# A change to a kernel

A Trainium2 kernel in Tile for eight cores. Each change is traced through the code before it is run; then its result is given, and at the end why.

## The inputs

From the reference program:

~~~python
kernel_name = 'mk_adj_ffn_d1_adj_r2_e09bed'
~~~

The reference program's inputs, by name, type and shape, before any split over the cores:

~~~text
x: bfloat16 [128, 128, 256]
adj: bfloat16 [128, 128]
L0_gnn_Wq: bfloat16 [256, 256]
L0_gnn_bq: bfloat16 [256]
L0_gnn_Wk: bfloat16 [256, 256]
L0_gnn_bk: bfloat16 [256]
L0_gnn_Wv: bfloat16 [256, 256]
L0_gnn_bv: bfloat16 [256]
L0_gnn_Wo: bfloat16 [256, 256]
L0_gnn_bo: bfloat16 [256]
L0_ffn_Wg: bfloat16 [256, 8]
L0_ffn_bg: bfloat16 [8]
L0_ffn_W1: bfloat16 [8, 256, 384]
L0_ffn_b1: bfloat16 [8, 384]
L0_ffn_W2: bfloat16 [8, 384, 256]
L0_ffn_b2: bfloat16 [8, 256]
~~~

## The kernel

This version passes the check below. Parts that the changes do not touch are left out, as marked.

~~~python
import numpy as np
import concourse.bass as bass
from concourse import mybir
from concourse.replica_groups import get_cc_xor_peer_info
BF = mybir.dt.bfloat16
HF = mybir.dt.float16
F32 = mybir.dt.float32
I32 = mybir.dt.int32
U32 = mybir.dt.uint32
ALU = mybir.AluOpType
AF = mybir.ActivationFunctionType
AX = mybir.AxisListType
NB, D, NE, HID = 16, 256, 8, 384
SCALE = float(1.0 / np.sqrt(32.0))
DEN_SCALE = 2.0 ** -14
SEGS = [(0, 10), (10, 16)]
NSEG = len(SEGS)
CAPS = [(b - a) * 128 for a, b in SEGS]
BS = 128
W = D + 4
BIG = 1 << 20
NBLKS = [(2 * 128 * (b - a) - NE) // BS + NE for a, b in SEGS]
NBLK = max(NBLKS)
SEG_OF = [s for s, (a, b) in enumerate(SEGS) for _ in range(a, b)]
CHUNKS = [[(t, t + 2) for t in range(a, b, 2)] for a, b in SEGS]
CHUNK_OF = [(t - t % 2, t - t % 2 + 2) for t in range(NB)]
CLAMPED = "every table entry is clamped on the vector engine to the range given here"
FLAGGED = "the flag is 128 less a sum of 128 zeros and ones"
ROWS = [NE * c + 256 for c in CAPS]
def input_shard_spec():
    return {"x": (("core_a", "core_b", "hbm"), None, None)}
def kernel(tc, ins, outs):
# ... lines 33 to 36 left out
    with contextlib.ExitStack() as st:
        st.enter_context(nc.allow_low_precision(reason="integer-valued indices and counts"))
        cst = st.enter_context(tc.sbuf_pool(name="cst", bufs=1))
        wk = st.enter_context(tc.sbuf_pool(name="wk", bufs=2))
        fk = st.enter_context(tc.sbuf_pool(name="fk", bufs=3))
        ast = st.enter_context(contextlib.ExitStack())
        pa = ast.enter_context(tc.psum_pool(name="pa", bufs=1))
        pn = pa.tile([128, 512], F32, name="pn")
        pxp = pa.tile([128, 2, D], F32, name="pxp")
        ptp = pa.tile([128, 512], HF, name="ptp")
        prr = pn[:, 320:512]
        ast2 = st.enter_context(contextlib.ExitStack())
        pas = ast2.enter_context(tc.psum_pool(name="pas", bufs=1))
        pq = pas.tile([128, 512], F32, name="pq")
        psc = [pas.tile([128, 2, 2, 128], F32, name=f"psc{r}") for r in range(4)]
        x_sb = cst.tile([128, NB, D], BF, name="x_sb")
        wq = cst.tile([128, 2, D], BF, name="wq")
        wkk = cst.tile([128, 2, D], BF, name="wkk")
        wv = cst.tile([128, 2, D], BF, name="wv")
        wo = cst.tile([128, 2, D], BF, name="wo")
        wg = cst.tile([128, 2, NE], BF, name="wg")
        w1 = cst.tile([128, NE * 2 * HID], BF, name="w1")
        w2 = cst.tile([128, NE * 3 * D], BF, name="w2")
        adj = cst.tile([128, 128], BF, name="adj")
        brow = cst.tile([8, 128], BF, name="brow")
        b1r = cst.tile([NE, HID], BF, name="b1r")
        bo_row = cst.tile([1, D], BF, name="bo_row")
        bg_row = cst.tile([128, NE], BF, name="bg_row")
# ... lines 65 to 82 left out
        b2all = cst.tile([128, NE * D], BF, name="b2all")
        zt = cst.tile([128, 2 * W], HF, name="zt")
        nc.vector.memset(zt[:].bitcast(F32), 0.0)
        ztv = zt[:].bitcast(I32).rearrange("p (a w) -> p a w", a=2)
        xn2a = cst.tile([128, NB, W], HF, name="xn2a")
        xn2i = xn2a[:].bitcast(I32)
        xg = [nc.dram_tensor(f"xg{s}", (ROWS[s], W), HF) for s in range(NSEG)]
        yg = [nc.dram_tensor(f"yg{s}", (2 * CAPS[s], D), HF) for s in range(NSEG)]
        def clear(s):
            k = ROWS[s] // 256
            for k0 in range(0, k, 8):
                k1 = min(k, k0 + 8)
                nc.sync.dma_start(out=xg[s][256 * k0:256 * k1, :].rearrange("(k p a) d -> p k (a d)", p=128, a=2),
                                  in_=zt[:].unsqueeze(1).to_broadcast([128, k1 - k0, 2 * W]))
        def late_loads(dep):
            nc.gpsimd.tensor_copy(w1[:, 0:1], dep)
            nc.gpsimd.tensor_copy(w2[:, 0:1], dep)
            nc.gpsimd.tensor_copy(b2all[:, 0:1], dep)
            index_columns()
            clear(0)
            nc.sync.dma_start(out=w1[:].rearrange("p (e c n) -> p e c n", e=NE, c=2), in_=g("ffn_W1").rearrange("e (c p) n -> p e c n", p=128))
            nc.sync.dma_start(out=w2[:].rearrange("p (e c n) -> p e c n", e=NE, c=3), in_=g("ffn_W2").rearrange("e (c p) n -> p e c n", p=128))
            nc.sync.dma_start(out=b2all[:], in_=g("ffn_b2").rearrange("(o e) n -> o (e n)", o=1).to_broadcast([128, NE * D]))
            clear(1)
        idh = cst.tile([128, 128], HF, name="idh")
        idb = cst.tile([128, 128], BF, name="idb")
# ... lines 109 to 112 left out
        mhalf = cst.tile([128, 4], F32, name="mhalf")
        nc.gpsimd.memset(mhalf[:], -0.5)
        row1 = cst.tile([128, 128], HF, name="row1")
        nc.gpsimd.memset(row1[:], 0.0)
        nc.gpsimd.memset(row1[0:1, :], 1.0)
        bo_f = cst.tile([128, D], HF, name="bo_f")
        nc.gpsimd.memset(bo_f[:], 0.0)
        mb = cst.tile([128, 128], BF, name="mb")
        big = 1e9 / SCALE
        nc.vector.tensor_scalar(out=mb[:], in0=adj[:], scalar1=big, scalar2=-big, op0=ALU.mult, op1=ALU.add)
        ones_h = cst.tile([128, 128], HF, name="ones_h")
        nc.gpsimd.memset(ones_h[:], 1.0)
        tri = cst.tile([128, 128], HF, name="tri")
        nc.gpsimd.affine_select(out=tri[:], in_=ones_h[:], pattern=[[1, 128]], compare_op=ALU.is_gt,
                                fill=0.0, base=0, channel_multiplier=-1)
        iota_e = cst.tile([128, NE], F32, name="iota_e")
        iota_i = cst.tile([128, 64], I32, name="iota_i")
        nc.gpsimd.iota(iota_i[:, 0:NE], pattern=[[1, NE]], base=0, channel_multiplier=0)
        nc.vector.tensor_copy(iota_e[:], iota_i[:, 0:NE])
        iota_b = cst.tile([128, NBLK], F32, name="iota_b")
        nc.gpsimd.iota(iota_i[:, 8:8 + NBLK], pattern=[[1, NBLK]], base=0, channel_multiplier=0)
        nc.vector.tensor_copy(iota_b[:], iota_i[:, 8:8 + NBLK])
        iota_p = cst.tile([128, 1], F32, name="iota_p")
# ... lines 136 to 138 left out
        for sg in range(NSEG):
            ebase = cst.tile([128, NE], F32, name=f"ebase{sg}")
            nc.vector.tensor_scalar(out=ebase[:], in0=iota_e[:], scalar1=float(CAPS[sg]), scalar2=None, op0=ALU.mult)
            ebases.append(ebase)
        b256 = cst.tile([128, NBLK], F32, name="b256")
        nc.vector.tensor_scalar(out=b256[:], in0=iota_b[:], scalar1=float(BS), scalar2=None, op0=ALU.mult)
        i256 = cst.tile([128, max(CAPS) // BS], F32, name="i256")
        nc.vector.tensor_scalar(out=i256[:], in0=iota_b[:, 0:max(CAPS) // BS], scalar1=float(BS), scalar2=None, op0=ALU.mult)
        le8 = cst.tile([128, NE, NE], F32, name="le8")
        nc.vector.tensor_tensor(out=le8[:], in0=iota_e[:].unsqueeze(1).to_broadcast([128, NE, NE]),
                                in1=iota_e[:].unsqueeze(2).to_broadcast([128, NE, NE]), op=ALU.is_le)
        bT = cst.tile([128, 8], F32, name="bT")
# ... lines 151 to 153 left out
        bvT = cst.tile([128, 2], BF, name="bvT")
# ... lines 155 to 159 left out
        def index_columns():
            nc.gpsimd.memset(ztv[:, :, 0:1], BIG)
            nc.gpsimd.memset(ztv[:, :, W // 2 - 1:W // 2], BIG)
            for sg, (a, b) in enumerate(SEGS):
                for k, col in ((1, 0), (0, W // 2 - 1)):
                    nc.gpsimd.iota(xn2i[:, a:b, col:col + 1], pattern=[[128, b - a], [0, 1]], base=k * CAPS[sg], channel_multiplier=1)
        x1 = cst.tile([128, NB, D], F32, name="x1")
        oh = cst.tile([128, NB, 2, NE], HF, name="oh")
        posi = cst.tile([128, NB, 2], I32, name="posi")
        gt = cst.tile([128, NB, 2], F32, name="gt")
        mvall = cst.tile([128, NB, 2], F32, name="mvall")
        mxs = cst.tile([128, NB, 8], F32, name="mxs")
        xn = cst.tile([128, NB, D], HF, name="xn")
        v = cst.tile([128, 8, 8, 33], HF, name="v")
        nc.gpsimd.memset(v[:, :, :, 32:33], DEN_SCALE)
        def rstd(mv, n, nm):
            rs = wk.tile([128, n], F32, name="rs" + nm)
            ve = wk.tile([128, n], F32, name="ve" + nm)
            nc.vector.tensor_scalar(out=ve[:], in0=mv[:, :, 1], scalar1=1e-5, scalar2=None, op0=ALU.add)
            nc.gpsimd.tensor_tensor(out=rs[:], in0=ve[:], in1=mhalf[:, 0:n], op=ALU.pow)
            return rs
        mv1, rs1 = {}, {}
        def run(*gs):
            gs = list(gs)
            while gs:
                for x in list(gs):
                    if next(x, 0) == 0:
                        gs.remove(x)
        def seq(*gs):
            for x in gs:
                yield from x
        def ln1_stats(n):
            q, j = n // 4, n % 4
            if j == 0:
                mv1[q] = wk.tile([128, 4, 2], F32, name="mva", bufs=3)
            stt = wk.tile([128, 6], F32, name="stta", bufs=4)
            nc.vector.bn_stats(out=stt[:], in_=x_sb[:, n, :])
            yield 1
            nc.vector.bn_aggr(out=mv1[q][:, j, :], in_=stt[:])
        def ln1_fin(q):
            rs1[q] = rstd(mv1[q], 4, "a")
        def ln1_apply(q):
            for j in range(4):
                nc.vector.tensor_scalar(out=xn[:, 4 * q + j, :], in0=x_sb[:, 4 * q + j, :], scalar1=mv1[q][:, j, 0:1],
                                        scalar2=rs1[q][:, j:j + 1], op0=ALU.subtract, op1=ALU.mult)
                yield 1
        qkv = {}
        def qkv_group(q, bk=None):
            xnT = wk.tile([128, 2, 512], HF, name="xnT")
            qT = wk.tile([128, 2, 512], HF, name="qT")
            kT = wk.tile([128, 2, 512], HF, name="kT")
            qkv[q] = (qT, kT)
            bk = bk or [pq[:]] * 6
            def tr(c):
                for j in range(4):
                    nc.tensor.transpose(ptp[:, 128 * j:128 * j + 128], xn[:, 4 * q + j, 128 * c:128 * c + 128], idh[:])
                nc.vector.tensor_copy(xnT[:, c, :], ptp[:])
            def proj_qk(w, dst, b0, c):
                po = bk[b0 + c]
                for k in range(2):
                    nc.tensor.matmul(po, w[:, k, 128 * c:128 * c + 128], xnT[:, k, :], start=(k == 0), stop=(k == 1))
                nc.scalar.activation(dst[:, c, :], po, AF.Identity, bias=bT[:, b0 + c:b0 + c + 1])
            def proj_v(jj):
                po = bk[4 + jj]
                for j in range(2):
                    for k in range(2):
                        nc.tensor.matmul(po[:, D * j:D * j + D], xnT[:, k, 128 * (2 * jj + j):128 * (2 * jj + j) + 128], wv[:, k, :],
                                         start=(k == 0), stop=(k == 1))
                vs = 4 * (q % 2) + 2 * jj
                nc.scalar.copy(v[:, vs:vs + 2, :, 0:32], po.rearrange("p (j h d) -> p j h d", j=2, h=8))
# ... lines 230 to 232 left out
        def scores(u):
# ... lines 234 to 238 left out
            E_ = wk.tile([128, 4, 2, 2, 128], BF, name="E_")
# ... lines 240 to 251 left out
        def attnv_mm(u, b):
            E_ = Es[u]
            for c in range(2):
                for r in range(4):
                    h = 4 * c + r
                    nc.tensor.matmul(nm[:, h, :], E_[:, r, b, c, :], v[:, (2 * u + b) % 8, h, :], start=True, stop=True)
        def attnv_n(u, b):
            if b == 0:
                ans[u] = wk.tile([128, 2, 8, 32], HF, name="an")
            rec = wk.tile([128, 8], F32, name="rec")
            nc.vector.reciprocal(rec[:], nm[:, :, 32])
            nc.vector.scalar_tensor_tensor(out=ans[u][:, b], in0=nm[:, :, 0:32], scalar=DEN_SCALE,
                                           in1=rec[:].unsqueeze(2).to_broadcast([128, 8, 32]), op0=ALU.mult, op1=ALU.mult)
        mv2s, xn2s, rss, aTs = {}, {}, {}, {}
        tpj = ptp[:].rearrange("p (j c n) -> p j c n", j=2, c=2)
        def proj_t(u):
            an = ans[u]
            for j in range(2):
                for c in range(2):
                    nc.tensor.transpose(tpj[:, j, c, :], an[:, j, 4 * c:4 * c + 4, :].rearrange("p h d -> p (h d)"), idh[:])
        def proj_e(u):
            aT = wk.tile([128, 2, 2, 128], HF, name="aT")
            nc.vector.tensor_copy(aT[:], tpj)
            aTs[u] = aT
        def proj_x(u):
            nc.tensor.matmul(pxp[:], idb[:], x_sb[:, 2 * u:2 * u + 2, :], start=True, stop=False, skip_group_check=True)
            nc.tensor.matmul(pxp[:], row1[:], bo_f[:].unsqueeze(1).to_broadcast([128, 2, D]), start=False, stop=False, skip_group_check=True)
        def proj_o(u):
            aT = aTs.pop(u)
            for j in range(2):
                for c in range(2):
                    nc.tensor.matmul(pxp[:, j, :], aT[:, j, c, :], wo[:, c, :], start=False, stop=(j == 1 and c == 1), skip_group_check=True)
            nc.scalar.copy(x1[:, 2 * u:2 * u + 2, :], pxp[:])
        def ln2_stats(u):
            mv = mvall[:, 2 * u:2 * u + 2, :]
            mv2s[u] = mv
            stt = wk.tile([128, 2, 6], F32, name="sttb")
            for j in range(2):
                nc.vector.bn_stats(out=stt[:, j, :], in_=x1[:, 2 * u + j, :])
                yield 1
            for j in range(2):
                nc.vector.bn_aggr(out=mv[:, j, :], in_=stt[:, j, :])
                yield 1
            rss[u] = rstd(mv, 2, "b")
        def ln2_apply(u):
            mv, rs = mv2s.pop(u), rss.pop(u)
            xn2 = xn2a[:, 2 * u:2 * u + 2, 2:2 + D]
            for j in range(2):
                nc.vector.tensor_scalar(out=xn2[:, j, :], in0=x1[:, 2 * u + j, :], scalar1=mv[:, j, 0:1],
                                        scalar2=rs[:, j:j + 1], op0=ALU.subtract, op1=ALU.mult)
            xn2s[u] = xn2
        def route_t(u):
            xn2 = xn2s[u]
            tp = ptp[:].rearrange("p (c j n) -> p c j n", c=2, j=2)
            for c in range(2):
                for j in range(2):
                    nc.tensor.transpose(tp[:, c, j, :], xn2[:, j, 128 * c:128 * c + 128], idh[:])
        def route_e(u):
            xn2T = wk.tile([128, 2, 256], HF, name="xn2T")
            nc.vector.tensor_copy(xn2T[:], ptp[:].rearrange("p (c n) -> p c n", c=2))
            xn2s[u, "T"] = xn2T
        def route_r(u):
            xn2T = xn2s.pop((u, "T"))
            rp = pxp[:, 0, 0:16].rearrange("p (j e) -> p j e", j=2)
            for j in range(2):
                for c in range(2):
                    nc.tensor.matmul(rp[:, j, :], xn2T[:, c, 128 * j:128 * j + 128], wg[:, c, :],
                                     start=(c == 0), stop=(c == 1), skip_group_check=True)
        acc_prev = [None]
        As = {}
        def route_top(u):
            t = 2 * u
            rp = pxp[:, 0, 0:16].rearrange("p (j e) -> p j e", j=2)
            s = wk.tile([128, 2, NE], F32, name="s")
            nc.vector.tensor_tensor(out=s[:], in0=rp, in1=bg_row[:].unsqueeze(1).to_broadcast([128, 2, NE]), op=ALU.add)
            yield 1
            ix = wk.tile([128, 2, 8], U32, name="ix")
# ... lines 329 to 334 left out
            ixf = wk.tile([128, 2, 2], F32, name="ixf")
# ... lines 336 to 340 left out
            A = wk.tile([128, 2, NE], HF, name="A")
            nc.vector.tensor_tensor(out=A[:], in0=oh[:, t:t + 2, 0, :], in1=oh[:, t:t + 2, 1, :], op=ALU.add)
            As[u] = A
        def route_rank(u):
            t = 2 * u
            A = As.pop(u)
            rk = prr[:, 0:16].rearrange("p (j e) -> p j e", j=2)
            first = t == SEGS[SEG_OF[t]][0]
            for j in range(2):
                nc.tensor.matmul(rk[:, j, :], tri[:], A[:, j, :], start=True, stop=(first and j == 0), skip_group_check=True)
                if not first:
                    nc.tensor.matmul(rk[:, j, :], ones_h[:], acc_prev[0][:], start=False, stop=(j == 0), skip_group_check=True)
                if j == 1:
                    nc.tensor.matmul(rk[:, j, :], ones_h[:], A[:, 0, :], start=False, stop=True, skip_group_check=True)
            acc = wk.tile([128, NE], HF, name="acc", bufs=3)
            nc.vector.tensor_tensor(out=acc[:], in0=A[:, 0, :], in1=A[:, 1, :], op=ALU.add)
            if not first:
                nc.vector.tensor_tensor(out=acc[:], in0=acc[:], in1=acc_prev[0][:], op=ALU.add)
            acc_prev[0] = acc
        def route_pos(u):
            t = 2 * u
            rk = prr[:, 0:16].rearrange("p (j e) -> p j e", j=2)
            rkb = wk.tile([128, 2, NE], F32, name="rkb")
            nc.vector.tensor_tensor(out=rkb[:], in0=rk, in1=ebases[SEG_OF[t]][:].unsqueeze(1).to_broadcast([128, 2, NE]), op=ALU.add)
            yield 1
            tmp = wk.tile([128, 2, 2, NE], F32, name="tmp")
            nc.vector.tensor_tensor(out=tmp[:], in0=oh[:, t:t + 2], in1=rkb[:].unsqueeze(2).to_broadcast([128, 2, 2, NE]), op=ALU.mult)
            yield 1
            nc.vector.tensor_reduce(out=posi[:, t:t + 2, :], in_=tmp[:], axis=AX.X, op=ALU.add)
        def scatter(u, j):
            t = 2 * u
            seg = SEG_OF[t]
            for k, c0 in ((0, 2), (1, 0)):
                inst = nc.gpsimd.indirect_dma_start(
                    out=xg[seg][:, :], out_offset=bass.IndirectOffsetOnAxis(ap=posi[:, t + j, k:k + 1], axis=0),
                    in_=xn2a[:, t + j, c0:c0 + D + 2], in_offset=None, element_offset=c0)
                tc.declare_no_dep(inst.ins, group=f"sc{seg}", reason="scatters write distinct rows")
                tc.add_to_no_dep_group(f"sc{seg}", inst.ins)
        def gates(seg):
            a, b = SEGS[seg]
            TPS = b - a
            d12 = wk.tile([128, TPS], F32, name=f"d12{seg}", bufs=1)
            nc.vector.tensor_tensor(out=d12[:], in0=mxs[:, a:b, 1], in1=mxs[:, a:b, 0], op=ALU.subtract)
            ge = wk.tile([128, TPS], F32, name=f"ge{seg}", bufs=1)
            nc.scalar.activation(ge[:], d12[:], AF.Exp)
            gp = wk.tile([128, TPS], F32, name=f"gp{seg}", bufs=1)
            nc.vector.tensor_scalar(out=gp[:], in0=ge[:], scalar1=1.0, scalar2=None, op0=ALU.add)
            nc.vector.reciprocal(gt[:, a:b, 0], gp[:])
            nc.vector.tensor_tensor(out=gt[:, a:b, 1], in0=gt[:, a:b, 0], in1=ge[:], op=ALU.mult)
        def table(seg, tabs):
            cp = prr[:, 32:40]
            nc.tensor.matmul(cp, ones_h[:], acc_prev[0][:], start=True, stop=True, skip_group_check=True)
            n256, NBLK, CAP = CAPS[seg] // BS, NBLKS[seg], CAPS[seg]
            gtm = wk.tile([128, NE, n256], F32, name=f"gtm{seg}", bufs=1)
            nc.vector.tensor_tensor(out=gtm[:], in0=cp.unsqueeze(2).to_broadcast([128, NE, n256]),
                                    in1=i256[:, 0:n256].unsqueeze(1).to_broadcast([128, NE, n256]), op=ALU.is_gt)
            nbk = wk.tile([128, NE], F32, name="nbk")
            nc.vector.tensor_reduce(out=nbk[:], in_=gtm[:], axis=AX.X, op=ALU.add)
            lm = wk.tile([128, NE, NE], F32, name="lm")
            nc.vector.tensor_tensor(out=lm[:], in0=le8[:], in1=nbk[:].unsqueeze(1).to_broadcast([128, NE, NE]), op=ALU.mult)
            ends = wk.tile([128, NE], F32, name="ends")
            nc.vector.tensor_reduce(out=ends[:], in_=lm[:], axis=AX.X, op=ALU.add)
            geb = wk.tile([128, NBLK, NE], F32, name=f"geb{seg}", bufs=1)
            nc.vector.tensor_tensor(out=geb[:], in0=iota_b[:, 0:NBLK].unsqueeze(2).to_broadcast([128, NBLK, NE]),
                                    in1=ends[:].unsqueeze(1).to_broadcast([128, NBLK, NE]), op=ALU.is_ge)
            ebk = wk.tile([128, NBLK], F32, name=f"ebk{seg}", bufs=1)
            nc.vector.tensor_reduce(out=ebk[:], in_=geb[:], axis=AX.X, op=ALU.add)
            voff = wk.tile([128, NE], F32, name="voff")
            nc.vector.tensor_scalar(out=voff[:], in0=nbk[:], scalar1=-float(BS), scalar2=float(CAP), op0=ALU.mult, op1=ALU.add)
            nc.vector.tensor_tensor(out=geb[:], in0=geb[:], in1=voff[:].unsqueeze(1).to_broadcast([128, NBLK, NE]), op=ALU.mult)
            off = wk.tile([128, NBLK], F32, name=f"off{seg}", bufs=1)
            nc.vector.tensor_reduce(out=off[:], in_=geb[:], axis=AX.X, op=ALU.add)
            nc.vector.tensor_tensor(out=off[:], in0=off[:], in1=b256[:, 0:NBLK], op=ALU.add)
            tbl = wk.tile([1, 3, NBLK], I32, name=f"tbl{seg}", bufs=1)
            nc.vector.tensor_scalar(out=tbl[:, 0, :], in0=off[0:1, :], scalar1=float(NE * CAP), scalar2=None, op0=ALU.min)
            nc.vector.tensor_scalar(out=tbl[:, 1, :], in0=ebk[0:1, :], scalar1=float(NE - 1), scalar2=768.0, op0=ALU.min, op1=ALU.mult)
            nc.vector.tensor_scalar(out=tbl[:, 2, :], in0=ebk[0:1, :], scalar1=float(NE - 1), scalar2=float(D), op0=ALU.min, op1=ALU.mult)
            ohb = wk.tile([NE, NBLK], BF, name=f"ohb{seg}", bufs=1)
            nc.vector.tensor_scalar(out=ohb[:], in0=ebk[0:NE, :], scalar1=iota_p[0:NE, :], scalar2=None, op0=ALU.is_equal)
            yield 1
            bps = prr[:, 48:48 + 3 * NBLK].rearrange("p (c b) -> p c b", c=3)
            for c in range(3):
                nc.tensor.matmul(bps[:, c, :], b1r[:, 128 * c:128 * c + 128], ohb[:], start=True, stop=True, skip_group_check=True)
            yield 1
            bias = wk.tile([128, 3, NBLK], F32, name=f"bias{seg}", bufs=1)
            nc.vector.tensor_copy(bias[:], bps)
            _, offs = nc.values_load_multi_w_load_instructions(tbl[0:1, 0, :], engines=[mybir.EngineType.SP], min_val=0, max_val=NE * CAP,
                skip_runtime_bounds_check_because=CLAMPED)
            tabs.append((offs, tbl, bias))
            yield 1
            gates(seg)
        def table_regs(offs, tbl, bias, eng=mybir.EngineType.DVE):
            _, wofs = nc.values_load_multi_w_load_instructions(tbl[0:1, 1, :], engines=[mybir.EngineType.PE], min_val=0, max_val=(NE - 1) * 768,
                skip_runtime_bounds_check_because=CLAMPED)
            _, eids = nc.values_load_multi_w_load_instructions(tbl[0:1, 2, :], engines=[eng], min_val=0, max_val=(NE - 1) * D,
                skip_runtime_bounds_check_because=CLAMPED)
            return offs, wofs, eids, bias
        xTs, hTs, dis = {}, {}, {}
        xbs = {}
        def blk_ld(seg, b, offs):
            xb = fk.tile([128, W], HF, name=f"xb{seg}", bufs=8 if seg == 0 else NBLKS[1])
            nc.sync.dma_start(out=xb[:], in_=xg[seg][bass.ds(offs[b], BS), :])
            xbs[seg, b] = xb
        def blk_x(pf, tbufs, seg, b, offs, wofs, eids, bias):
            xb = xbs.pop((seg, b))
            tp = pf.tile([128, 2, 128], HF, name="tpb", bufs=tbufs)
            for c in range(2):
                nc.tensor.transpose(tp[:, c, :], xb[:, 2 + 128 * c:130 + 128 * c], idh[:])
            xT = fk.tile([128, 2, 128], HF, name="xT", bufs=5)
            nc.vector.tensor_copy(xT[:], tp[:])
            xi = xb[:].bitcast(I32)
            di = fk.tile([128, 1], I32, name="di", bufs=6)
            nc.vector.scalar_tensor_tensor(out=di[:], in0=xi[:, 0:1], scalar=float(BIG), in1=xi[:, W // 2 - 1:W // 2],
                                           op0=ALU.subtract, op1=ALU.add)
            xTs[seg, b] = xT
            dis[seg, b] = di
        def dyn(w, base, reg, n):
            return w[:, base:base + (NE - 1) * 768 + n][:, bass.ds(reg, n)]
        def blk_h(pf, hbufs, seg, b, offs, wofs, eids, bias):
            xT = xTs.pop((seg, b))
            ps = pf.tile([128, 3, 128], F32, name="ps1", bufs=hbufs)
            for c in range(3):
                for k in range(2):
                    nc.tensor.matmul(ps[:, c, :], dyn(w1, k * HID + 128 * c, wofs[b], 128), xT[:, k, :],
                                     start=(k == 0), stop=(k == 1))
            hT = fk.tile([128, 3, 128], HF, name="hT", bufs=4)
            for c in range(3):
                nc.scalar.activation(hT[:, c, :], ps[:, c, :], AF.Gelu, bias=bias[:, c, b:b + 1])
            hTs[seg, b] = hT
        def blk_y(pf, ybufs, seg, b, offs, wofs, eids, bias):
            hT = hTs.pop((seg, b))
            yp = pf.tile([128, D], F32, name="yp", bufs=ybufs)
            for c in range(3):
                nc.tensor.matmul(yp[:], hT[:, c, :], dyn(w2, c * D, wofs[b], D), start=(c == 0), stop=(c == 2 and seg == 0))
            yb = fk.tile([128, D], HF, name="yb", bufs=8)
            if seg == 0:
                nc.vector.tensor_tensor(out=yb[:], in0=yp[:], in1=b2all[:, bass.ds(eids[b], D)], op=ALU.add)
            else:
                nc.tensor.matmul(yp[:], row1[:], b2all[:, bass.ds(eids[b], D)], start=False, stop=True)
                nc.scalar.copy(yb[:], yp[:])
            inst = nc.gpsimd.indirect_dma_start(
                out=yg[seg][:, :], out_offset=bass.IndirectOffsetOnAxis(ap=dis.pop((seg, b))[:], axis=0),
                in_=yb[:], in_offset=None, bounds_check=2 * CAPS[seg] - 1, oob_is_err=False)
            tc.declare_no_dep(inst.ins, group=f"yc{seg}", reason="every token's two results are distinct rows")
            tc.add_to_no_dep_group(f"yc{seg}", inst.ins)
        def blocks(pf, bufs, seg, b0, b1, tab, lead=2):
            for i in range(b0, b1 + lead):
                if seg == 0 and i == b0:
                    for b in range(b0, min(b0 + 7, b1)):
                        blk_ld(seg, b, tab[0])
                elif seg == 0 and i + 6 < b1:
                    blk_ld(seg, i + 6, tab[0])
                if i < b1:
                    blk_x(pf, bufs[0], seg, i, *tab)
                if b0 <= i - lead + 1 < b1:
                    blk_h(pf, bufs[1], seg, i - lead + 1, *tab)
                if b0 <= i - lead < b1:
                    blk_y(pf, bufs[2], seg, i - lead, *tab)
                    yield 1
        obs = {}
        ysd = {}
        def fetch(c0, c1):
            seg = SEG_OF[c0]
            a = c0 - SEGS[seg][0]
            rows = yg[seg][:, :].rearrange("(k t p) d -> k p t d", k=2, p=128)
            ysd[c0] = []
            for k in range(2):
                y = fk.tile([128, c1 - c0, D], HF, name=f"y{k}", bufs=4)
                (nc.scalar if seg else nc.sync).dma_start(out=y[:], in_=rows[k][:, a:a + c1 - c0, :])
                ysd[c0].append(y)
        def combine(t):
            c0, c1 = CHUNK_OF[t]
            if t == c0:
                obs[c0] = x_sb[:, c0:c1, :]
            ys = ysd[c0]
            nc.vector.scalar_tensor_tensor(out=x1[:, t, :], in0=ys[0][:, t - c0, :], scalar=gt[:, t, 0:1], in1=x1[:, t, :],
                                           op0=ALU.mult, op1=ALU.add)
            nc.vector.scalar_tensor_tensor(out=obs[c0][:, t - c0, :], in0=ys[1][:, t - c0, :], scalar=gt[:, t, 1:2], in1=x1[:, t, :],
                                           op0=ALU.mult, op1=ALU.add)
            if t == c1 - 1:
                send(c0)
        def send(c0):
            dst, recv = landing[c0], sems[c0]
            for arm in tc.SwitchCoreId([mybir.EngineType.Pool]):
                rank = arm.logical % 8
                if rank:
                    peer = get_cc_xor_peer_info(arm.logical, rank, node_id_4=arm.node_id_4)
                    cc.remote_dma(dst[:, rank - 1], obs[c0], remote_sem=recv, pid=peer.peer_pid, routing_id=peer.peer_routing_id,
                                  dma_engine_mask=peer.peer_dma_mask)
                else:
                    cc.wait_entry_barrier(synchronizes=[dst[:]])
                    inc = 0
# ... lines 533 to 536 left out
        def store(c0, c1):
            for arm in tc.SwitchCoreId([mybir.EngineType.SP]):
                if arm.logical % 8 == 0:
                    for r in range(8):
                        src = landing[c0][:, r - 1] if r else obs[c0]
                        nc.sync.dma_start(out=out[16 * r + c0:16 * r + c1].rearrange("b t d -> t b d"), in_=src)
        def attention_flag():
            ok = wk.tile([128, NB], F32, name="ok", bufs=1)
            nc.vector.tensor_scalar(out=ok[:], in0=mvall[:, :, 1], scalar1=-1.0, scalar2=None, op0=ALU.is_lt)
            okm = wk.tile([128, 1], HF, name="okm", bufs=1)
            nc.vector.tensor_reduce(out=okm[:], in_=ok[:], axis=AX.X, op=ALU.min)
            nc.tensor.matmul(prr[:, 160:161], ones_h[:], okm[:], start=True, stop=True, skip_group_check=True)
            fl = wk.tile([1, 1], I32, name="fl", bufs=1)
            nc.vector.tensor_scalar(out=fl[:], in0=prr[0:1, 160:161], scalar1=-1.0, scalar2=128.0, op0=ALU.mult, op1=ALU.add)
            return fl
        def exact_path():
            for sg in range(NSEG):
                clear(sg)
                n = 2 * CAPS[sg] // 256
                ztz = wk.tile([128, 2, 512], HF, name="qT")
                nc.vector.memset(ztz[:].bitcast(F32), 0.0)
                nc.sync.dma_start(out=yg[sg][:, :].rearrange("(k p a) d -> p k (a d)", p=128, a=2),
                                  in_=ztz[:, 0:1, :].to_broadcast([128, n, 512]))
            nc.vector.memset(gt[:], 0.0)
            b1T = wk.tile([128, 3, NE], F32, name="b1T", bufs=1)
            if True:
                bk = [pn, ptp, pxp]
                pt = bk[1][:, 0:256].rearrange("p (c n) -> p c n", c=2)
                ptb = bk[1][:].bitcast(BF)[:, 0:256]
                pp = bk[0][:, 0:256].rearrange("p (c n) -> p c n", c=2)
                pS = bk[0][:, 256:384]
# ... lines 568 to 570 left out
                idf = wk.tile([128, 128], F32, name="idf", bufs=1)
# ... lines 572 to 575 left out
                with tc.For_i(0, NB, 1) as i:
                    at = lambda t: t[:, bass.ds(i, 1), :].rearrange("p o d -> p (o d)")
                    xi = wk.tile([128, 2, 512], HF, name="xnT")
                    nc.vector.tensor_copy(xi[:, 0, 0:D], at(xn))
                    for c in range(2):
                        nc.tensor.transpose(pt[:, c, :], xi[:, 0, 128 * c:128 * c + 128], idh[:])
                    xT = fk.tile([128, 2, 128], HF, name="xT", bufs=5)
                    nc.vector.tensor_copy(xT[:], pt)
                    qk = []
                    for w, nm_, b0 in ((wq, "qT", 0), (wkk, "kT", 2)):
                        tf = wk.tile([128, 2, 512], HF, name=nm_)
                        f = tf[:].rearrange("p c n -> p (c n)").bitcast(F32)[:, 0:256].rearrange("p (c n) -> p c n", c=2)
                        for c in range(2):
                            for k in range(2):
                                nc.tensor.matmul(pp[:, c, :], w[:, k, 128 * c:128 * c + 128], xT[:, k, :], start=(k == 0), stop=(k == 1))
                            nc.scalar.activation(f[:, c, :], pp[:, c, :], AF.Identity, bias=bT[:, b0 + c:b0 + c + 1])
                        qk.append(f)
                    vt = wk.tile([128, 2, 8, 32], HF, name="an")
                    vf = vt[:].rearrange("p a h d -> p (a h d)").bitcast(F32)
                    for k in range(2):
                        nc.tensor.matmul(po, xT[:, k, :], wv[:, k, :], start=(k == 0), stop=(k == 1))
                    nc.vector.tensor_copy(vf, po)
                    sA = wk.tile([128, 4, 2, 2, 128], BF, name="E_")
                    sf = sA[:].rearrange("p a b c n -> p (a b c n)").bitcast(F32)
                    sB = wk.tile([128, 4, 2, 2, 128], BF, name="E_")
                    pf_ = sB[:].rearrange("p a b c n -> p (a b c n)").bitcast(F32)
                    mx = wk.tile([128, 3, 8], F32, name="mxx")
                    for h in range(8):
                        c, r = h // 4, h % 4
                        sh = sf[:, 128 * h:128 * h + 128]
                        nc.tensor.matmul(pS, qk[0][32 * r:32 * r + 32, c, :], qk[1][32 * r:32 * r + 32, c, :], start=True, stop=True)
                        nc.vector.tensor_tensor(out=sh, in0=pS, in1=mb[:], op=ALU.add)
                        nc.vector.tensor_reduce(out=mx[:, 0, h:h + 1], in_=sh, axis=AX.X, op=ALU.max)
                        nc.vector.tensor_scalar(out=sh, in0=sh, scalar1=mx[:, 0, h:h + 1], scalar2=None, op0=ALU.subtract)
                        nc.scalar.activation(sh, sh, AF.Exp, scale=SCALE)
                        nc.vector.tensor_reduce(out=mx[:, 1, h:h + 1], in_=sh, axis=AX.X, op=ALU.add)
                        nc.vector.reciprocal(mx[:, 2, h:h + 1], mx[:, 1, h:h + 1])
                        nc.vector.tensor_scalar(out=sh, in0=sh, scalar1=mx[:, 2, h:h + 1], scalar2=None, op0=ALU.mult)
                        nc.tensor.transpose(pT, sh, idf[:])
                        nc.vector.tensor_copy(pf_[:, 128 * h:128 * h + 128], pT)
                        nc.tensor.matmul(po[:, 32 * h:32 * h + 32], pf_[:, 128 * h:128 * h + 128], vf[:, 32 * h:32 * h + 32],
                                         start=True, stop=True, skip_group_check=True)
                    av = wk.tile([128, 2, 2, 128], BF, name="aT")
                    nc.vector.tensor_copy(av[:, 0].rearrange("p c n -> p (c n)"), po)
                    for c in range(2):
                        nc.tensor.transpose(ptb[:, 128 * c:128 * c + 128], av[:, 0, c, :], idb[:])
                    nc.vector.tensor_copy(av[:, 1].rearrange("p c n -> p (c n)"), ptb[:, 0:256])
                    nc.tensor.matmul(py, row1[:], bo_f[:], start=True, stop=False)
                    for c in range(2):
                        nc.tensor.matmul(py, av[:, 1, c, :], wo[:, c, :], start=False, stop=(c == 1))
                    nc.vector.tensor_tensor(out=at(x1), in0=py, in1=at(x_sb), op=ALU.add)
                    stt = wk.tile([128, 6], F32, name="stx")
                    nc.vector.bn_stats(out=stt[:], in_=at(x1))
                    mv = wk.tile([128, 1, 2], F32, name="mvx")
                    nc.vector.bn_aggr(out=mv[:, 0, :], in_=stt[:])
                    rs = rstd(mv, 1, "x")
                    xn2 = fk.tile([128, D], HF, name="yb", bufs=8)
                    nc.vector.tensor_scalar(out=xn2[:], in0=at(x1), scalar1=mv[:, 0, 0:1], scalar2=rs[:], op0=ALU.subtract, op1=ALU.mult)
                    for c in range(2):
                        nc.tensor.transpose(pt[:, c, :], xn2[:, 128 * c:128 * c + 128], idh[:])
                    x2T = fk.tile([128, 2, 128], HF, name="xT", bufs=5)
                    nc.vector.tensor_copy(x2T[:], pt)
                    for k in range(2):
                        nc.tensor.matmul(po[:, 0:NE], x2T[:, k, :], wg[:, k, :], start=(k == 0), stop=(k == 1))
                    lg = wk.tile([128, NE], F32, name="lgx")
                    nc.vector.tensor_tensor(out=lg[:], in0=po[:, 0:NE], in1=bg_row[:], op=ALU.add)
                    m8 = wk.tile([128, NE], F32, name="m8x")
                    nc.vector.max(out=m8[:], in_=lg[:])
                    ix = wk.tile([128, NE], U32, name="ixx")
                    nc.vector.max_index(out=ix[:], in_max=m8[:], in_values=lg[:])
                    ixf = wk.tile([128, 2], F32, name="ixfx")
                    nc.vector.tensor_copy(ixf[:], ix[:, 0:2])
                    gg = wk.tile([128, 3], F32, name="ggx")
                    nc.vector.tensor_tensor(out=gg[:, 0:1], in0=m8[:, 1:2], in1=m8[:, 0:1], op=ALU.subtract)
                    nc.scalar.activation(gg[:, 1:2], gg[:, 0:1], AF.Exp)
                    nc.vector.tensor_scalar(out=gg[:, 2:3], in0=gg[:, 1:2], scalar1=1.0, scalar2=None, op0=ALU.add)
                    nc.vector.reciprocal(gg[:, 0:1], gg[:, 2:3])
                    nc.vector.tensor_tensor(out=gg[:, 1:2], in0=gg[:, 0:1], in1=gg[:, 1:2], op=ALU.mult)
                    we = wk.tile([128, 2, NE], F32, name="wex")
                    for k in range(2):
                        nc.vector.tensor_scalar(out=we[:, k, :], in0=iota_e[:], scalar1=ixf[:, k:k + 1], scalar2=gg[:, k:k + 1],
                                                op0=ALU.is_equal, op1=ALU.mult)
                    nc.vector.tensor_tensor(out=we[:, 0, :], in0=we[:, 0, :], in1=we[:, 1, :], op=ALU.add)
                    for e in range(NE):
                        hT = fk.tile([128, 3, 128], HF, name="hT", bufs=4)
                        for c in range(3):
                            for k in range(2):
                                o = e * 768 + k * HID + 128 * c
                                nc.tensor.matmul(pS, w1[:, o:o + 128], x2T[:, k, :], start=(k == 0), stop=(k == 1))
                            nc.scalar.activation(hT[:, c, :], pS, AF.Gelu, bias=b1T[:, c, e:e + 1])
                        for c in range(3):
                            o = e * 768 + c * D
                            nc.tensor.matmul(py, hT[:, c, :], w2[:, o:o + D], start=(c == 0), stop=(c == 2))
                        yt = wk.tile([128, 2, 8, 32], HF, name="an")
                        yf = yt[:].rearrange("p a h d -> p (a h d)").bitcast(F32)
                        nc.vector.tensor_tensor(out=yf, in0=py, in1=b2all[:, D * e:D * e + D], op=ALU.add)
                        nc.vector.scalar_tensor_tensor(out=at(x1), in0=yf, scalar=we[:, 0, e:e + 1], in1=at(x1), op0=ALU.mult, op1=ALU.add)
        for i in range(14):
            nc.tensor.matmul(pq[:], zt[:, 0:128], zt[:, 0:512], start=True, stop=True)
        run(*[ln1_stats(n) for n in range(4)])
        ln1_fin(0)
        run(ln1_apply(0))
        ms = st.enter_context(contextlib.ExitStack())
        ms.enter_context(tc.manual_schedule(engines={mybir.EngineType.PE, mybir.EngineType.Activation, mybir.EngineType.DVE, mybir.EngineType.Pool}))
        bank = lambda t: t[:].rearrange("p b c n -> p (b c n)")
        g0 = qkv_group(0, [pq[:], pn[:], pxp[:].rearrange("p a n -> p (a n)"), bank(psc[3]), pq[:], pn[:]])
        for i, f in enumerate(g0[:6]):
            f()
            if i == 2:
                late_loads(qkv[0][0][:, 0, 0:1])
        scores(0)
        for f in g0[6:]:
            f()
        run(*[ln1_stats(n) for n in range(4, 8)])
        ln1_fin(1)
        run(*[ln1_stats(n) for n in range(8, 12)])
        run(ln1_apply(1))
        ln1_fin(2)
        mkqkv = lambda gq: qkv_group(gq, [pq[:], pn[:], pq[:], pq[:], pn[:], pq[:]]) if gq < NB // 4 else [lambda: None] * 8
        pcn = mkqkv(1)
        for f in pcn[:3]:
            f()
        tabs, gens = [], []
        NPRE = 12
        NU = NB // 2
        pc = []
        nop = lambda: None
        def step(lst):
            for ge in list(lst):
                if next(ge, 0) == 0:
                    lst.remove(ge)
        none = lambda: iter(())
        for u in range(NU + 3):
            if u == NU:
                ms.close()
                ast2.close()
            gq = u // 2 + 1
            even = u % 2 == 0
# ... lines 714 to 741 left out
            if live(u - 2):
                route_t(u - 2)
            run(route_pos(u - 3) if live(u - 3) else none(), ln2_stats(u - 1) if live(u - 1) else none())
            if live(u - 2):
                route_e(u - 2)
            if live(u - 3):
                scatter(u - 3, 0)
                scatter(u - 3, 1)
            (pcn[3] if even else pc[6])()
            if live(u - 2):
                route_r(u - 2)
            (pcn[4] if even else pc[7])()
            fill = none()
            if not even and gq + 2 < NB // 4:
                fill = seq(*[ln1_stats(4 * (gq + 2) + i) for i in range(4)])
            elif even and gq + 1 < NB // 4:
                fill = ln1_apply(gq + 1)
            run(route_top(u - 2) if live(u - 2) else none(), fill)
            if not even and gq + 2 < NB // 4:
                ln1_fin(gq + 2)
            (pcn[5] if even else pcn[2])()
            if live(u - 3) and any(2 * (u - 3) + 2 == b for _, b in SEGS):
                gens.append(table(SEG_OF[2 * (u - 3)], tabs))
            step(gens)
        while gens:
            step(gens)
        flag = attention_flag()
        tabs[0] = table_regs(*tabs[0])
        bad = nc.values_load(flag[0:1, 0:1], min_val=0, max_val=128, skip_runtime_bounds_check_because=FLAGGED)
        pf = ast2.enter_context(tc.psum_pool(name="pf", bufs=1, reuse_waits="tile"))
        FB = (1, 2, 2)
        run(blocks(pf, FB, 0, 0, NPRE, tabs[0]))
        with tc.If(bad > 0):
            exact_path()
        ms = st.enter_context(contextlib.ExitStack())
        ms.enter_context(tc.manual_schedule(engines={mybir.EngineType.PE, mybir.EngineType.Activation, mybir.EngineType.DVE, mybir.EngineType.Pool, mybir.EngineType.SP}))
        nxt = 0
        for i, _ in enumerate(blocks(pf, FB, 0, NPRE, NBLKS[0], tabs[0], 3)):
            while i >= 3 and nxt < min(NBLKS[1], 2 * (i - 2)):
                blk_ld(1, nxt, tabs[1][0])
                nxt += 1
        for b in range(nxt, NBLKS[1]):
            blk_ld(1, b, tabs[1][0])
        tabs[1] = table_regs(*tabs[1], eng=mybir.EngineType.PE)
        firsts = [a for ch in CHUNKS for a, _ in ch]
        landing = {a: cst.tile([128, 7, b - a, D], BF, name=f"ev{a}") for ch in CHUNKS for a, b in ch}
        cc = st.enter_context(tc.collective(replica_groups=[list(range(8))], shared_outs=[landing[a][:] for a in firsts], sems=len(firsts)))
        sems = dict(zip(firsts, cc.sems))
        done = []
        def steps(seg):
            chs = CHUNKS[seg]
            for c in chs[:2]:
                fetch(*c)
            yield 1
            for i, c in enumerate(chs):
                if i + 2 < len(chs):
                    fetch(*chs[i + 2])
                for t in range(*c):
                    combine(t)
                    yield 1
                done.append(c)
        prev = steps(0)
        for b, _ in enumerate(blocks(pf, FB, 1, 0, NBLKS[1], tabs[1], 3)):
            if b > 0 and next(prev, 0) == 0 or len(done) > 1:
                if done:
                    store(*done.pop(0))
        run(prev)
        ms.close()
        for _ in steps(1):
            if done:
                store(*done.pop(0))
        while done:
            store(*done.pop(0))
~~~

## The check

Each version is built for the chip and then run in the instruction-level simulator with its race detector on. The run must end, and the outputs must be finite and agree with the reference within bounds. A version can fail by a data race, a semaphore race, a deadlock, NaN or inf, wrong values, a read of memory that it has not written, or a refusal by the build. The simulator fills memory that was never written with NaN and refuses most reads of bytes that still belong to an earlier tile. Tile gives a tile its slot at its first write; tiles of one tag take their slots in the order in which the code first writes them, while other ready work may be reordered; a deadlock over slots is found when the kernel is built.

## Change 1, to the kernel above

~~~diff
--- before.py
+++ after.py
@@ -435,19 +435,20 @@
             _, eids = nc.values_load_multi_w_load_instructions(tbl[0:1, 2, :], engines=[eng], min_val=0, max_val=(NE - 1) * D,
                 skip_runtime_bounds_check_because=CLAMPED)
             return offs, wofs, eids, bias
-        xTs, hTs, dis = {}, {}, {}
+        xTs, hTs, dis, pfs = {}, {}, {}, []
         xbs = {}
         def blk_ld(seg, b, offs):
             xb = fk.tile([128, W], HF, name=f"xb{seg}", bufs=8 if seg == 0 else NBLKS[1])
             nc.sync.dma_start(out=xb[:], in_=xg[seg][bass.ds(offs[b], BS), :])
             xbs[seg, b] = xb
-        def blk_x(pf, tbufs, seg, b, offs, wofs, eids, bias):
+        def blk_x(tp, seg, b, offs, wofs, eids, bias):
             xb = xbs.pop((seg, b))
-            tp = pf.tile([128, 2, 128], HF, name="tpb", bufs=tbufs)
+            if tp is None:
+                tp = pfs[0].tile([128, 2, 128], HF, name="tpb")[:]
             for c in range(2):
                 nc.tensor.transpose(tp[:, c, :], xb[:, 2 + 128 * c:130 + 128 * c], idh[:])
             xT = fk.tile([128, 2, 128], HF, name="xT", bufs=5)
-            nc.vector.tensor_copy(xT[:], tp[:])
+            nc.vector.tensor_copy(xT[:], tp)
             xi = xb[:].bitcast(I32)
             di = fk.tile([128, 1], I32, name="di", bufs=6)
             nc.vector.scalar_tensor_tensor(out=di[:], in0=xi[:, 0:1], scalar=float(BIG), in1=xi[:, W // 2 - 1:W // 2],
@@ -456,9 +457,10 @@
             dis[seg, b] = di
         def dyn(w, base, reg, n):
             return w[:, base:base + (NE - 1) * 768 + n][:, bass.ds(reg, n)]
-        def blk_h(pf, hbufs, seg, b, offs, wofs, eids, bias):
+        def blk_h(ps, seg, b, offs, wofs, eids, bias):
             xT = xTs.pop((seg, b))
-            ps = pf.tile([128, 3, 128], F32, name="ps1", bufs=hbufs)
+            if ps is None:
+                ps = pfs[0].tile([128, 3, 128], F32, name="ps1", bufs=2)[:]
             for c in range(3):
                 for k in range(2):
                     nc.tensor.matmul(ps[:, c, :], dyn(w1, k * HID + 128 * c, wofs[b], 128), xT[:, k, :],
@@ -467,35 +469,38 @@
             for c in range(3):
                 nc.scalar.activation(hT[:, c, :], ps[:, c, :], AF.Gelu, bias=bias[:, c, b:b + 1])
             hTs[seg, b] = hT
-        def blk_y(pf, ybufs, seg, b, offs, wofs, eids, bias):
+        def blk_y(yp, seg, b, offs, wofs, eids, bias):
             hT = hTs.pop((seg, b))
-            yp = pf.tile([128, D], F32, name="yp", bufs=ybufs)
+            if yp is None:
+                yp = pfs[0].tile([128, D], F32, name="yp", bufs=2)[:]
             for c in range(3):
-                nc.tensor.matmul(yp[:], hT[:, c, :], dyn(w2, c * D, wofs[b], D), start=(c == 0), stop=(c == 2 and seg == 0))
+                nc.tensor.matmul(yp, hT[:, c, :], dyn(w2, c * D, wofs[b], D), start=(c == 0), stop=(c == 2 and seg == 0))
             yb = fk.tile([128, D], HF, name="yb", bufs=8)
             if seg == 0:
-                nc.vector.tensor_tensor(out=yb[:], in0=yp[:], in1=b2all[:, bass.ds(eids[b], D)], op=ALU.add)
+                nc.vector.tensor_tensor(out=yb[:], in0=yp, in1=b2all[:, bass.ds(eids[b], D)], op=ALU.add)
             else:
-                nc.tensor.matmul(yp[:], row1[:], b2all[:, bass.ds(eids[b], D)], start=False, stop=True)
-                nc.scalar.copy(yb[:], yp[:])
+                nc.tensor.matmul(yp, row1[:], b2all[:, bass.ds(eids[b], D)], start=False, stop=True)
+                nc.scalar.copy(yb[:], yp)
             inst = nc.gpsimd.indirect_dma_start(
                 out=yg[seg][:, :], out_offset=bass.IndirectOffsetOnAxis(ap=dis.pop((seg, b))[:], axis=0),
                 in_=yb[:], in_offset=None, bounds_check=2 * CAPS[seg] - 1, oob_is_err=False)
             tc.declare_no_dep(inst.ins, group=f"yc{seg}", reason="every token's two results are distinct rows")
             tc.add_to_no_dep_group(f"yc{seg}", inst.ins)
-        def blocks(pf, bufs, seg, b0, b1, tab, lead=2):
-            for i in range(b0, b1 + lead):
-                if seg == 0 and i == b0:
-                    for b in range(b0, min(b0 + 7, b1)):
+        wide = []
+        def blocks(seg, tab, lead=3):
+            n = NBLKS[seg]
+            for i in range(n + lead):
+                if seg == 0:
+                    for b in range(0 if i == 0 else i + 6, min(i + 7, n)):
                         blk_ld(seg, b, tab[0])
-                elif seg == 0 and i + 6 < b1:
-                    blk_ld(seg, i + 6, tab[0])
-                if i < b1:
-                    blk_x(pf, bufs[0], seg, i, *tab)
-                if b0 <= i - lead + 1 < b1:
-                    blk_h(pf, bufs[1], seg, i - lead + 1, *tab)
-                if b0 <= i - lead < b1:
-                    blk_y(pf, bufs[2], seg, i - lead, *tab)
+                if i < n:
+                    blk_x(ptp[:, 0:256].rearrange("p (c n) -> p c n", c=2) if wide and i % 2 else None, seg, i, *tab)
+                if 0 <= i - lead + 1 < n:
+                    b = i - lead + 1
+                    blk_h(pn[:, 0:384].rearrange("p (c n) -> p c n", c=3) if wide and b % 3 == 2 else None, seg, b, *tab)
+                if 0 <= i - lead < n:
+                    b = i - lead
+                    blk_y(pxp[:, 0, :] if wide and b % 3 == 2 else None, seg, b, *tab)
                     yield 1
         obs = {}
         ysd = {}
@@ -558,6 +563,11 @@
                 nc.sync.dma_start(out=yg[sg][:, :].rearrange("(k p a) d -> p k (a d)", p=128, a=2),
                                   in_=ztz[:, 0:1, :].to_broadcast([128, n, 512]))
             nc.vector.memset(gt[:], 0.0)
+            for xb in xbs.values():
+                for col in (0, W // 2 - 1):
+                    nc.vector.memset(xb[:].bitcast(I32)[:, col:col + 1], BIG)
+            for di in dis.values():
+                nc.vector.memset(di[:], BIG)
             b1T = wk.tile([128, 3, NE], F32, name="b1T", bufs=1)
             if True:
                 bk = [pn, ptp, pxp]
@@ -768,16 +778,17 @@
         flag = attention_flag()
         tabs[0] = table_regs(*tabs[0])
         bad = nc.values_load(flag[0:1, 0:1], min_val=0, max_val=128, skip_runtime_bounds_check_because=FLAGGED)
-        pf = ast2.enter_context(tc.psum_pool(name="pf", bufs=1, reuse_waits="tile"))
-        FB = (1, 2, 2)
-        run(blocks(pf, FB, 0, 0, NPRE, tabs[0]))
-        with tc.If(bad > 0):
-            exact_path()
-        ms = st.enter_context(contextlib.ExitStack())
-        ms.enter_context(tc.manual_schedule(engines={mybir.EngineType.PE, mybir.EngineType.Activation, mybir.EngineType.DVE, mybir.EngineType.Pool, mybir.EngineType.SP}))
+        pf = st.enter_context(tc.psum_pool(name="pf", bufs=1, reuse_waits="tile"))
+        pfs.append(pf)
         nxt = 0
-        for i, _ in enumerate(blocks(pf, FB, 0, NPRE, NBLKS[0], tabs[0], 3)):
-            while i >= 3 and nxt < min(NBLKS[1], 2 * (i - 2)):
+        for i, _ in enumerate(blocks(0, tabs[0])):
+            if i == NPRE:
+                with tc.If(bad > 0):
+                    exact_path()
+                ms = st.enter_context(contextlib.ExitStack())
+                ms.enter_context(tc.manual_schedule(engines={mybir.EngineType.PE, mybir.EngineType.Activation, mybir.EngineType.DVE, mybir.EngineType.Pool, mybir.EngineType.SP}))
+                wide.append(1)
+            while i >= NPRE + 3 and nxt < min(NBLKS[1], 2 * (i - NPRE - 2)):
                 blk_ld(1, nxt, tabs[1][0])
                 nxt += 1
         for b in range(nxt, NBLKS[1]):
@@ -801,7 +812,7 @@
                     yield 1
                 done.append(c)
         prev = steps(0)
-        for b, _ in enumerate(blocks(pf, FB, 1, 0, NBLKS[1], tabs[1], 3)):
+        for b, _ in enumerate(blocks(1, tabs[1])):
             if b > 0 and next(prev, 0) == 0 or len(done) > 1:
                 if done:
                     store(*done.pop(0))
~~~

### Trace

1. Hunks, in order.
   - `xTs, hTs, dis, pfs`: adds the list `pfs`, which will hold the PSUM pool.
   - `blk_x`, `blk_h`, `blk_y`: each takes a PSUM view, or `None` for a pool tile (`tpb` 1 slot, `ps1` 2, `yp` 2).
   - `blocks`: one generator per segment, lead 3, with `wide` switching some blocks to `ptp`, `pn` and `pxp`.
   - `exact_path`: DVE memsets of two int32 columns of each `xbs` tile and of each `dis` tile.
   - Main part: `pf` moves to `st`; the `If` stands inside the segment 0 loop at `i == NPRE`; the segment 1 prefetch is rebased by `NPRE`.
   - Segment 1 loop: new call only.

2. State at the `If`. `NBLKS[0]` is (2560-8)//128+8 = 27 and `NBLKS[1]` is (1536-8)//128+8 = 19. The generator yields after `blk_y` of b = i-3, so outer i = 12 is inner i = 15. Loads have run to block 21, `blk_x` to 15, `blk_h` to 13, `blk_y` to 12. Hence `xbs` holds 16..21, `xTs` 14 and 15, `hTs` 13, `dis` 13, 14 and 15. The old code drained everything before the branch; this one does not.

3. If the branch is taken, do half-done blocks spoil the zeroed `yg`? Blocks 13..15 scatter through `dis`, all set by `nc.vector.memset(di[:], BIG)`. Blocks 16..21 compute (BIG - BIG) + BIG = BIG from columns 0 and W//2-1 = 129 of the 130 int32 columns. BIG = 1048576 exceeds `2 * CAPS[seg] - 1` = 2559, and `oob_is_err=False` drops the rows. Blocks 22..26 are loaded after `clear(0)`, whose `zt` rows carry BIG in the same columns by `index_columns`. Blocks 0..12 scattered earlier, and the zeroing DMA is not in group `yc0`, so Tile orders it after them and before later scatters. All 27 are covered.

4. Segment 1: could a load precede `clear(1)`? The first `blk_ld(1, ...)` needs i >= 15, where the bound is 2*(15-14) = 2; the branch was traced at i = 12. At i = 26 the bound is min(19, 24) = 19. All 19 have slots, since `xb1` has 19. Closed by `i >= NPRE + 3`.

5. Memset legality. `xb` is HF of 260 columns, 520 bytes, viewed as int32 just as `blk_x` views it; `di` is int32. Both are SBUF writes of a 4-byte dtype by DVE, and 2^20 is exact in fp32. The tiles were written by the load DMA or by DVE before, and later readers follow the whole `If`. If it is not taken, the old contents stand.

6. Slots across the `If`, for tags that `exact_path` shares. `xT` has 5: 14 and 15 are live, and the loop body writes two (`xT`, `x2T`), leaving three slots for them. `yb` has 8, and all earlier ones are past their scatter or wait on it. `di` and `xb0` are not allocated inside.
   `hT` has 4: block 13 is live, and the body writes eight, one per expert. Does one of the eight wait for block 13, whose reader is behind the branch? With a strict ring, 13 sits in slot 1 and the fourth expert would want slot 1, a cycle. Tile takes slots from a free pool, however, so three slots cycle among the eight: each is freed once its three w2 matmuls have read it, and the fourth slot stays with 13. This closes on free-pool allocation and remains the most exposed point.

7. Steady slots at lead 3. `xT`: at trip i, i-2..i are live, 3 of 5. `hT`: i-3 and i-2, 2 of 4. `di`: i-3..i, 4 of 6. `xb0`: trip 0 loads 0..6, then one per trip; i..i+6 is 7 of 8. At i = 21 the range is 27..min(28,27), empty, so loading stops at 26. Last trip i = 29 does only `blk_y` 26. Nothing needs a slot held by a later instruction.

8. PSUM space. `pn` is 2 KiB, `pxp` 2 KiB, `ptp` 1 KiB padded: 3 banks. `pf` is 1+2+2 = 5. Total 8. `ast2.close()` returned the five of `pas` at u == NU, before `pf` opens on `st`. `pa` lies under `ast`, which is not closed early, so the three fixed tiles are alive for every wide block.

9. Wide views. First trip i = 16: x 16 in `tpb`, h 14 (14 % 3 = 2) in `pn`, y 13 in `yp`. Next, i = 17: x 17 in `ptp`, h 15 in `ps1`, y 14 in `pxp`. Shapes: `ptp[:, 0:256]` HF is 2 x 128; `pn[:, 0:384]` is 1536 bytes of one bank; `pxp[:, 0, :]` is 256 fp32. Each is fully written before its copy or activation reads it. The three live in different banks, so h in `pn` and y in `pxp` never share a zero region.

10. Does `pn[:, 0:384]` meet `prr`, columns 320..511? The table for segment 1 copied its `bps` to the SBUF tile `bias`, and `attention_flag` read column 160 of `prr` into `fl`, both before any block. Tile's tracking on `pn` orders the new matmuls after those reads. Later reads of `prr` do not exist in the printed code.

11. Accumulation groups. `blk_h` opens c = 0, closes it at k = 1, then opens c = 1; the Trainium skill states that `first_mm` clears only bits, so finished sums stay. In `blk_y` the group is c = 0..2, plus the `row1` matmul in segment 1 with `stop=True`. Nothing else enters `pxp` between. Outside `exact_path`, earlier `pxp` groups end with a stop in `proj_qk`, `proj_o` and `route_r`. How `py`, `po` and `pT` are cut from `bk` is left out.

12. Order under `manual_schedule`. PE runs x(i), h(i-2), y(i-3); DVE runs copy(i), di(i), add(i-3); ScalarE runs the gelus of i-2, plus the y copy in segment 1. x(17) in `ptp` needs the copy of 15 only through older work, and y in `pxp` recurs every third block, after its reader. Every wait points backwards. The reads by another engine are semaphore-ordered by Tile, which also serialises two engines on one bank.

13. Names and views: `tp`, `ps`, `yp` are now APs on both paths (`[:]` on pool tiles), and `pfs` is filled before the first `next`. `tabs[0]` has been through `table_regs`, and `tabs[1]` likewise before `blocks(1, tabs[1])`; `blk_ld(1, ...)` uses only its entry 0, present in both forms.

14. Weighing. No fault is met on the printed lines. The riskiest new access is the work carried over the `If`: its results are closed by the BIG memsets, and its live `hT` 13 by allocation from free slots. A build-time slot deadlock on `hT` would be the first failure if that did not hold. The forecast is a pass.

Verdict before the run: it passes the check (chance of passing: 75 in 100).

### Result

The version deadlocked.

~~~text
concourse.bass_interp.DeadlockException: Deadlock detected!
Tile hT_2352 (needed by I-2140, BassTileConditionalBlock from kernel.py::786) is waiting for a slot of tag 'hT' (without tag= or offset=, a tile's tag is its name) of pool 'fk' (bufs=4); only 1 of that tag's slots is held (by hT_2127), but this control-flow block can't start until as many are free as its body uses.
If the tiles on a line above must be live at the same time, raise bufs= for their tag or give some of them another tag.
Core 0, ins I-2483, InstDMACopy from kernel.py::442 deadlocked waiting for instruction I-2146, InstDMACopy from kernel.py::95 to complete in instruction I-2483
Core 0, ins I-2483, InstDMACopy from kernel.py::442 deadlocked waiting for instruction I-2143, InstDMACopy from kernel.py::95 to complete in instruction I-2483
Core 0, ins I-2488, InstTensorCopy from kernel.py::451 deadlocked waiting for instruction I-2331, InstTensorCopy from kernel.py::647 to start in instruction I-2488
Core 0, ins I-2490, InstTensorScalarPtr from kernel.py::454 deadlocked waiting for instruction I-2158, InstMemset from kernel.py::568 to complete in instruction I-2490
Core 0, ins I-2490, InstTensorScalarPtr from kernel.py::454 deadlocked waiting for instruction I-2159, InstMemset from kernel.py::568 to complete in instruction I-2490
Core 0, ins I-2490, InstTensorScalarPtr from kernel.py::454 deadlocked waiting for instruc
~~~

## Trying a fix

The message puts the wait at the `If` block itself (I-2140, line 786), not at an expert inside it: tag `hT` has 4 slots, `hT_2127` holds one, and the block starts only when as many are free as its body uses. Change 1 moved `with tc.If(bad > 0):` to `i == NPRE`, inner trip 15. By then `blk_h` has written blocks 0 to 13 and `blk_y` has read 0 to 12, so block 13 holds a slot until a `blk_y` behind the `If`. `exact_path` writes eight `hT` tiles per trip, evidently spreading over all 4 slots; 3 are free. Step 6 assumed three would do. The remaining lines, cut at the end, are waits behind the block. The body must need at most 3. One tile hoisted above the expert loop needs 1 and no space. `xT` needs 2 of 3 free.

~~~diff
--- before.py
+++ after.py
@@ -667,6 +667,6 @@
                                                 op0=ALU.is_equal, op1=ALU.mult)
                     nc.vector.tensor_tensor(out=we[:, 0, :], in0=we[:, 0, :], in1=we[:, 1, :], op=ALU.add)
+                    hT = fk.tile([128, 3, 128], HF, name="hT", bufs=4)
                     for e in range(NE):
-                        hT = fk.tile([128, 3, 128], HF, name="hT", bufs=4)
                         for c in range(3):
                             for k in range(2):
~~~

The body now takes one `hT` slot beside the one held by block 13, 2 of 4, so the block can start. Each expert's gelus wait for the previous expert's `w2` matmuls through tracked accesses of the one tile, all pointing backwards. SBUF and PSUM totals do not change. What remains is a fault that the deadlock hid, most likely in the wide views of `pn`, `ptp` and `pxp`, or in the work carried over the `If`. A pass is more likely. Chance of passing: 77 in 100.

The patched version passed the check.

The run confirms that the branch can start beside block 13 once the body takes one `hT` slot. That cures the fault, though the patched version was not run on a chip. It rules out an overlap of one expert's gelus with the previous expert's w2 matmuls inside `exact_path`; the change stands whole. A tag of its own for the body's tile, which the message also suggests, would serve too if SBUF has the space; that was not run.

## Why change 1 failed

The rule that decides comes from the message: where, as here, the body's tiles of a tag hold no slot yet, a conditional block starts only when as many slots of that tag are free as its body uses, here eight tiles capped at four by `bufs=4`. In the kernel before, `run(blocks(pf, FB, 0, 0, NPRE, tabs[0]))` drained blocks 0 to 11, all that had been begun, so no `hT` was held at the branch.

On a chip. The build stops while the instructions are being ordered, so no program exists and nothing reaches a chip.

The trace in hindsight. Step 6 reached the right tag, count and holder, then closed the question with "Tile takes slots from a free pool, however, so three slots cycle among the eight". That overlooked that an `If` is scheduled as one unit, which can't start until as many slots are free as its body uses.

Step 12's "Every wait points backwards" is false for the same reason: the `If` waits for `blk_y` of block 13, which comes after it.

Step 7's "Nothing needs a slot held by a later instruction" holds for the steady trips only. Step 14 names the actual failure but ranks it as covered, so its "No fault is met on the printed lines" is false too. The patched version, with one `hT` tile in the body and everything else as traced, passed.

To carry over. When a change leaves pipeline tiles live across a Tile `If`, for each tag that the body also allocates add the slots held to the slots the body uses, capped at `bufs`. If the body's tiles of that tag hold no slot yet, the sum exceeds `bufs` and the holder's last reader has to wait for the `If`, the build deadlocks, even where the body could run with fewer slots.
